# A change to a kernel

A Trainium2 kernel in raw Bass. Each change is traced through the code before it is run; then its result is given, and at the end why.

## The inputs

From the reference program:

~~~python
kernel_name = 'mk_macaron_d1_jaxref_r8_d34b66'
~~~

The reference program's inputs, by name, type and shape:

~~~text
L0_attn_hidden_states: float32 [1, 2048, 512]
L0_attn_Wq: float32 [4096, 512]
L0_attn_Wk: float32 [1024, 512]
L0_attn_Wv: float32 [1024, 512]
L0_attn_Wo: float32 [512, 4096]
L0_attn_Wg: float32 [4096, 512]
L0_attn_Win: float32 [32, 512]
L0_attn_dt_bias: float32 [32]
L0_attn_A_log_bias: float32 [32]
L0_attn_gnorm_w: float32 [128]
L0_ffn_router_weight: float32 [64, 512]
L0_ffn_router_bias: float32 [64]
L0_ffn_expert_bias: float32 [64, 512]
~~~

## The kernel

This version passes the check below. Parts that the changes do not touch are left out, as marked.

~~~python
from contextlib import ExitStack
import numpy as np
import concourse.bass as bass
from concourse import mybir
F32 = mybir.dt.float32
BF16 = mybir.dt.bfloat16
ALU = mybir.AluOpType
ACT = mybir.ActivationFunctionType
AX = mybir.AxisListType
P = 128
HID = 512
KT = HID // P
H, KVH = 32, 8
G = H // KVH
L = 2048
NCH = L // P
BLK = 4
TB = BLK * P
NB = L // TB
NE = 64
# ... lines 21 to 26 left out
NFILL = 2 + 2 * G
PEEL = 3
# ... lines 29 to 35 stand in the diff
LO_POOL = {n: HI[n][:1] for n in HI}
# ... lines 37 to 48 left out
def z_turn(n, last=False):
# ... lines 50 to 53 left out
    b, item = divmod(use, NFILL)
    return FILL_BANK[item] if b else (item + 2) % 3
def out_bank(n, last):
    return OUT_BANK_END[n] if last and n in OUT_BANK_END else OUT_BANK[(n + 2) % BLK]
# ... lines 58 to 61 left out
def build(nc, x, cos, sin, masks, wall, rwt, rb, eb2, wint, dtb, alog, gn, out):
    rows_dram = nc.dram_tensor("rows_dram", (NCH, KVH, GW), F32).ap()
    with ExitStack() as ctx:
        def sb(name, shape, dt=F32):
            return ctx.enter_context(nc.sbuf_tensor(name, shape, dt))
# ... lines 67 to 70 left out
            def at(self, g, idx):
                assert self.base + idx >= 0 or (isinstance(g, int) and g * self.per + self.base + idx >= 0), "waits are above zero"
                return g * self.per + (self.base + idx + 1)
        ACC = sb("ACC", [P, NCH, HID])
# ... lines 75 to 86 left out
        DT = sb("DT", [P, NCH * H])
        DCH = sb("DCH", [P, NCH * H])
        NG = sb("NG", [P, NCH * H])
        ROWS = sb("ROWS", [P, 2, GW])
        AFTER = sb("AFTER", [P, P])
        IDF = sb("IDF", [P, P])
        IDB = sb("IDB", [P, P], BF16)
        HALF = sb("HALF", [P, G])
        EPSC = sb("EPSC", [P, G])
        GNH = sb("GNH", [P, 1])
        RWT = sb("RWT", [P, KT, NE])
# ... lines 98 to 110 stand in the diff
            return BANK[1] if f < NB else BANK[3]
        def mix(f, i):
            return BANK[2 + i] if f < NB else BANK[(2, 6, 4, 5)[i]]
        def xn(f, i):
            return XN[:, f % 2, i, :] if f < NB else TXN[:, (f - NB) % 3, i, :]
        def xnt(f, i):
            return XNT[:, i, :] if f < NB else TXNT[:, i, :]
        def memory(stack, tensors):
            return [stack.enter_context(nc.sbuf_tensor(name, shape, dt)) for name, shape, dt in tensors]
# ... lines 120 to 126 stand in the diff
        WVF = sb("WVF", [P, G, P])
# ... lines 128 to 130 left out
        SS = sb("SS", [P, G])
# ... lines 132 to 165 left out
        out_free = Sem("out_free", NCH, free=1)
# ... lines 167 to 204 left out
        f_mv, f_ve, f_rstd, f_nmr = ([Sem(f"{n}{w}", 1) for w in range(2)] for n in ("f_mv", "f_ve", "f_rstd", "f_nmr"))
# ... lines 206 to 212 stand in the diff
        f_tp2, f_xth, f_xtl = (Sem(n, 4) for n in ("f_tp2", "f_xth", "f_xtl"))
        d_dot, d_x, d_abs, d_e, d_e2, d_g, d_cum, d_exp, d_wj, d_turned, d_rows = (Sem(n, 1) for n in (
            "d_dot", "d_x", "d_abs", "d_e", "d_e2", "d_g", "d_cum", "d_exp", "d_wj", "d_turned", "d_rows"))
        d_sent, after_ready = Sem("d_sent"), Sem("after_ready")
# ... lines 217 to 223 stand in the diff
        block = ctx.enter_context(nc.Block())
# ... lines 225 to 232 left out
        def tab(T, g, n):
            at = n % NCH * H + n // NCH * G
# ... lines 235 to 251 stand in the diff
                             else wall[bass.ds(g, 1), i].rearrange("a p n -> (a p) n")).then_inc(w_landed[i % 2].sem, 16)
            def load_rows(g, n):
                at = g + n // NCH
                if n >= 2:
                    sp.wait_ge(decay_ready.sem, decay_ready.at(g, n - 2))
# ... lines 257 to 270 left out
            def step(g, n, last):
                if not (last and n >= NCH - 3):
                    load_rows(g, n + 3)
                for i in weights_at(LOADS, n, last):
# ... lines 275 to 281 stand in the diff
                step(KVH - 1, n, True)
            for k in range(NB - 1):
                sp.wait_ge(f_acc.sem, f_acc.at(NB + k, 3))
                sp.dma_start(out[k], ACC[:, k * BLK:(k + 1) * BLK, :]).then_inc(out_sent.sem, 16)
            for i in range(BLK):
                if i < 2:
                    sp.wait_ge(f_acc.sem, f_acc.at(2 * NB - 1, i))
                else:
                    sp.wait_ge(f_end.sem, f_end.at(0, i - 2))
                sp.dma_start(out[NB - 1][:, i, :], ACC[:, (NB - 1) * BLK + i, :]).then_inc(out_sent.sem, 16)
            sp.wait_ge(out_sent.sem, 16 * (NB - 1 + BLK))
# ... lines 293 to 339 stand in the diff
                if 2 <= f < NB:
                    pe.wait_ge(f_xtl.sem, f_xtl.at(f - 2, i))
# ... lines 342 to 351 left out
        def act_turned(act, f, chunks=range(BLK)):
            for i in chunks:
                act.wait_ge(f_tp.sem, f_tp.at(f, i))
                if f > NB:
                    act.wait_ge(f_lg.sem, f_lg.at(f - 1, 0))
                nc.scalar.activation(xnt(f, i), (BANK[0] if f == NB else mix(f, i))[:, :], ACT.Copy).then_inc(f_xnt.sem, 1)
        def pe_logits(pe, f, chunks=range(BLK)):
# ... lines 359 to 367 left out
            if BLK - 1 in chunks:
# ... lines 369 to 374 stand in the diff
            for i in range(BLK):
                ins = nc.vector.max(MX[:, i, :], LG[:, i, :])
            ins.then_inc(f_mx.sem, 1)
            dve.wait_ge(f_mx.sem, f_mx.at(f, 0))
            nc.vector.tensor_scalar(NM[:, :], MX[:, :, 0], -1.0, None, ALU.mult).then_inc(f_nm.sem, 1)
            for i in range(BLK):
                ins = nc.vector.match_replace(MR[:, i, :], MX[:, i, :], LG[:, i, :], -3.0e38)
# ... lines 382 to 414 stand in the diff
            ins.then_inc(f_wt.sem, 1)
        def act_weights(act, f):
            act.wait_ge(f_wt.sem, f_wt.at(f, 0))
            nc.scalar.activation(WT[:, :, :], turned(f)[:, 0:256].bitcast(BF16).rearrange("p (b t) -> p b t", b=BLK),
                                 ACT.Copy).then_inc(f_wtc.sem, 1)
        def pe_mix(pe, f):
            pe.wait_ge(f_wtc.sem, f_wtc.at(f, 0))
# ... lines 422 to 445 stand in the diff
                                               ALU.mult, ALU.add).then_inc(f_ax.sem, 1)
        def pool_sum(pool, f, i):
            pool.wait_ge(f_ax.sem, f_ax.at(f, i))
            A = chunks_of(f)
            nc.gpsimd.tensor_tensor(A[:, i, :], A[:, i, :], xn(f, i), ALU.add).then_inc(f_acc.sem, 1)
        def dve_last(dve, f, chunks):
# ... lines 452 to 455 left out
            for i in chunks:
                dve.wait_ge(f_ax.sem, f_ax.at(f, i))
                dve.wait_ge(f_mix.sem, f_mix.at(f, i))
                nc.vector.tensor_tensor(A[:, i, :], A[:, i, :], mix(f, i)[:, :], ALU.add).then_inc(f_end.sem, 1)
        def pe_turn2(pe, f):
            for i in range(BLK):
# ... lines 462 to 470 stand in the diff
                for k in range(KT):
                    ins = mm3(DOTS[:, (f * BLK + i) * H:(f * BLK + i + 1) * H],
                              XTH[:, k, tok:tok + P], XTL[:, k, tok:tok + P], WINH[:, k, :], WINL[:, k, :],
                              k == 0, k == KT - 1)
            ins.then_inc(d_dot.sem, 1)
        def act_turned2(act, f):
            for i in range(BLK):
                act.wait_ge(f_tp2.sem, f_tp2.at(f, i))
                nc.scalar.activation(XTH[:, :, f * TB + i * P:f * TB + (i + 1) * P],
                                     mix(f, i)[:, :].rearrange("p (k t) -> p k t", k=KT), ACT.Copy).then_inc(f_xth.sem, 1)
        def dve_turned2(dve, f):
            for i in range(BLK):
                dve.wait_ge(f_xth.sem, f_xth.at(f, i))
                tok = f * TB + i * P
# ... lines 485 to 529 stand in the diff
                ins = nc.tensor.matmul(B_T[:, j * BH:(j + 1) * BH], lhs, GF[:, f * BH:(f + 1) * BH], start=True, stop=True)
            ins.then_inc(d_cum.sem, 1)
        def act_sums(act, f):
            act.wait_ge(d_cum.sem, d_cum.at(f, 0))
            nc.scalar.activation(NG[:, f * BH:(f + 1) * BH], B_T[:, 0:BH], ACT.Copy, scale=-1.0)
            for j, dst in enumerate((EG, WJ, DCH)):
                ins = nc.scalar.activation(dst[:, f * BH:(f + 1) * BH], B_T[:, j * BH:(j + 1) * BH], ACT.Exp)
            ins.then_inc(d_exp.sem, 1)
        def pe_rows(pe, f):
            pe.wait_ge(d_exp.sem, d_exp.at(f, 0))
            if f:
                pe.wait_ge(d_rows.sem, d_rows.at(f - 1, 0))
            nc.tensor.transpose(B_T[:, 3 * BH:4 * BH], NG[:, f * BH:(f + 1) * BH], IDF[:, :]).then_inc(d_turned.sem, 1)
        def act_rows(act, f):
            act.wait_ge(d_turned.sem, d_turned.at(f, 0))
            nc.scalar.activation(NGT[:, f, :], B_T[:, 3 * BH:4 * BH], ACT.Copy).then_inc(d_rows.sem, 1)
        def pool_wj(pool, f):
            cols = slice(f * BH, (f + 1) * BH)
            pool.wait_ge(d_exp.sem, d_exp.at(f, 0))
            nc.gpsimd.tensor_tensor(WJ[:, cols], WJ[:, cols], DT[:, cols], ALU.mult).then_inc(d_wj.sem, 1)
        @block.tensor
# ... lines 551 to 573 stand in the diff
# ... lines 574 to 582 left out
            def fill(g, b, item, n, fresh, gw):
# ... lines 584 to 604 left out
                else:
                    t = t0 + (item - PG) * P
                    for k in range(KT):
# ... lines 608 to 610 left out
# ... lines 611 to 616 stand in the diff
# ... lines 617 to 669 left out
            def project_out(g, n, last=False):
# ... lines 671 to 681 left out
                for h in range(G):
# ... lines 683 to 686 left out
# ... lines 687 to 698 stand in the diff
            def step(g, n, last):
                b, s = divmod(n, BLK)
                def slot(x):
                    if x in filled(n, last):
                        fill(g, b + 1, filled(n, last)[x], n, b == NB - 1, g + 1)
                if not (last and n == NCH - 1):
# ... lines 705 to 710 stand in the diff
                    pe_turn(pe, NB, (n - NCH + 4,))
# ... lines 712 to 726 left out
                if last and n == NCH - 1:
# ... lines 728 to 734 stand in the diff
                step(KVH - 1, n, True)
# ... lines 736 to 751 left out
# ... lines 752 to 758 stand in the diff
            def split_hi(g, i):
                act.wait_ge(w_landed[i % 2].sem, g * (NPIECE // 2 * 16) + (i // 2 + 1) * 16)
                nc.scalar.activation(WH[:, i, :], STAGE[:, i % 2, :], ACT.Copy).then_inc(wh_ready.sem, 1)
# ... lines 762 to 792 left out
            def keys_hi(g, b):
                act.wait_ge(kt_full.sem, kt_full.at(g, b))
                act.wait_ge(cs_full.sem, cs_full.at(g, cs_event(4 * (b - 1) - 1)))
                nc.scalar.activation(KDH[:, b % 2, :], B_T[:, :], ACT.Copy).then_inc(kdh_ready.sem, 1)
# ... lines 797 to 808 left out
            def wv_hi(g, n):
                if n % NCH == NCH - 1:
                    return
                act.wait_ge(wvf_ready.sem, wvf_ready.at(g, cs_event(n)))
                act.wait_ge(cs_full.sem, cs_full.at(g, cs_event(n - 1)))
                nc.scalar.activation(WVH[:, :], WVF[:, :, :].rearrange("p h e -> p (h e)"), ACT.Copy).then_inc(wvh_ready.sem, 1)
# ... lines 815 to 820 left out
            def square(g, n):
# ... lines 822 to 826 left out
                for h in range(G):
                    ins = nc.scalar.activation(YF[:, h * P:(h + 1) * P], B_PV[:, h * P:(h + 1) * P], ACT.Square,
                                               scale=float(P) ** -0.5, accum_out=SS[:, h:h + 1])
                ins.then_inc(ss_ready.sem, 1)
            def zt_hi(g, n):
# ... lines 832 to 869 stand in the diff
# ... lines 870 to 875 left out
            def step(g, n, last):
# ... lines 877 to 908 left out
                if n:
# ... lines 910 to 916 stand in the diff
                if n % NCH == 2:
# ... lines 918 to 923 stand in the diff
                    slot("B")
# ... lines 925 to 930 stand in the diff
                    slot("C")
                if s == 1 and now:
                    slot("B")
# ... lines 934 to 946 stand in the diff
                step(KVH - 1, n, True)
# ... lines 948 to 956 stand in the diff
        @block.gpsimd
        def _(pool):
# ... lines 959 to 963 left out
            def split_lo(g, i):
                pool.wait_ge(wh_ready.sem, wh_ready.at(g, i))
                nc.gpsimd.tensor_tensor(WL[:, i, :], STAGE[:, i % 2, :], WH[:, i, :], ALU.subtract).then_inc(wl_of(i)[0].sem, 1)
# ... lines 967 to 1001 left out
            def inv_rms(g, n):
                pool.wait_ge(ss_ready.sem, ss_ready.at(g, n))
                nc.gpsimd.tensor_tensor(RM[:, :], SS[:, :], EPSC[:, :], ALU.add).then_inc(rm_ready.sem, 1)
                pool.wait_ge(rm_ready.sem, rm_ready.at(g, n))
                pool.wait_ge(z_ready.sem, z_ready.at(g, n - 1))
# ... lines 1007 to 1027 stand in the diff
            mask_rows(0, 0)
# ... lines 1029 to 1032 left out
            def step(g, n, last):
# ... lines 1034 to 1049 left out
                if s < 2 and now:
# ... lines 1051 to 1059 stand in the diff
                    wv_lo(g, n + 1)
# ... lines 1061 to 1068 left out
                if last and n == NCH - 2:
# ... lines 1070 to 1076 stand in the diff
                step(KVH - 1, n, True)
# ... lines 1078 to 1083 left out
        def _(dve):
# ... lines 1085 to 1113 stand in the diff
            def times_cos(g, b, j, use):
# ... lines 1115 to 1140 left out
            def keys_lo(g, b):
                dve.wait_ge(kdh_ready.sem, kdh_ready.at(g, b))
                dve.wait_ge(cs_full.sem, cs_full.at(g, cs_event(4 * (b - 1) - 1)))
                nc.vector.tensor_tensor(KDL[:, b % 2, :], B_T[:, :], KDH[:, b % 2, :], ALU.subtract).then_inc(turn_free.sem, 1)
# ... lines 1145 to 1204 left out
            def add_out(g, n, last=False):
                dve.wait_ge(out_full.sem, out_full.at(g, n))
                nc.vector.tensor_tensor(ACC[:, n % NCH, :], ACC[:, n % NCH, :], RING[out_bank(n, last)][:, :], ALU.add).then_inc(out_free.sem, 1)
            for item in range(NFILL):
                use = use_of(0, item)
                if item - 2 in (1, 2):
# ... lines 1211 to 1218 stand in the diff
                    silu2(0, 0, item - PG, use)
# ... lines 1220 to 1222 left out
            def step(g, n, last):
# ... lines 1224 to 1233 left out
                def next_lo():
                    for i in weights_at(LO_DVE, n, last):
# ... lines 1236 to 1241 stand in the diff
                    add(FILLS[0]["C"])
# ... lines 1243 to 1245 left out
                if s != 2 and n >= PEEL:
# ... lines 1247 to 1254 stand in the diff
                combine(g, n)
# ... lines 1256 to 1260 left out
                if s < 2 and now:
                    add(now["A"])
# ... lines 1263 to 1270 stand in the diff
                if s == 1 and n >= PEEL:
# ... lines 1272 to 1279 left out
                if n % NCH != 2:
# ... lines 1281 to 1287 stand in the diff
                step(KVH - 1, n, True)
# ... lines 1289 to 1310 left out
    masks = np.concatenate([(t[:, None] > t[None, :]), (t[:, None] <= t[None, :]), (t[:, None] == t[None, :])], 1).astype(f)
# ... lines 1312 to 1318 left out
    cos, sin, masks = constants()
# ... lines 1320 to 1332 left out
        "eb2": np.concatenate([a["expert_bias"]] * 2, 0), "wint": by_tile(a["Win"]), "dtb": rep(a["dt_bias"]),
# ... lines 1334 to 1342 left out
~~~

## The check

Each version is built for the chip and then run in the instruction-level simulator with its race detector on. The run must end, and the outputs must be finite and agree with the reference within bounds. A version can fail by a data race, a semaphore race, a deadlock, NaN or inf, wrong values, a read of memory that it has not written, or a refusal by the build. The simulator fills memory that was never written with NaN and refuses most reads of bytes that still belong to an earlier tile.

## Change 1, to the kernel above

~~~diff
--- before.py
+++ after.py
@@ -29,7 +29,7 @@
 FILLS = {0: {"A": 0, "B": 1, "C": 2}, 1: {"A": 3, "B": 4, "C": 5}, 2: {"A": 6, "B": 7}, 3: {"A": 8, "B": 9}}
 FILL_BANK = (0, 1, 2, 1, 0, 1, 2, 0, 2, 1)
 OUT_BANK = (0, 2, 1, 2)
-OUT_BANK_END = {10: 1, 11: 2, 12: 1, 13: 2, 14: 1, 15: 1}
+OUT_BANK_END = {10: 0, 11: 1, 12: 0, 13: 1, 14: 0, 15: 0}
 AFTER_FILL = {0: 3, 1: 2, 3: 2, 5: 2, 7: 3, 8: 2}
 AFTER_FILL_PEELED = {0: 3, 1: 3, 2: 3, 3: 2, 4: 4, 5: 2, 6: 4, 7: 3}
 HI = {9: (0, 1), 10: (2, 3), 11: (4, 5), 12: (6, 7), 13: (8, 9), 17: (10, 11), 18: (12, 13)}
@@ -98,13 +98,13 @@
         RB = sb("RB", [P, NE])
         EBH = sb("EBH", [P, HID], BF16)
         EBL = sb("EBL", [P, HID], BF16)
-        BS = sb("BS", [P, 2, BLK, 6])
-        MV = sb("MV", [P, 2, BLK, 2])
-        VE = sb("VE", [P, 2, BLK])
-        RSTD = sb("RSTD", [P, 2, BLK])
-        NMR = sb("NMR", [P, 2, BLK])
+        BS = sb("BS", [P, 2, 2, BLK, 6])
+        MV = sb("MV", [P, 2, 2, BLK, 2])
+        VE = sb("VE", [P, 2, 2, BLK])
+        RSTD = sb("RSTD", [P, 2, 2, BLK])
+        NMR = sb("NMR", [P, 2, 2, BLK])
         BANK = [ctx.enter_context(nc.psum_tensor(f"B{i}", [P, 512], F32)) for i in range(8)]
-        RING = (BANK[0], BANK[1], BANK[3])
+        RING = (BANK[1], BANK[3], BANK[0])
         B_S, B_PV, B_IN, B_CS, B_T = BANK[2], *BANK[4:8]
         LOGITS, DOTS = BANK[0], BANK[6]
         def turned(f):
@@ -120,7 +120,7 @@
         with ExitStack() as over:
             MASKS, ONES, DTB, ALOG, SPD, GF, NGT = memory(over, (
                 ("MASKS", [P, 3, P], F32), ("ONES", [P, P], F32), ("DTB", [P, H], F32), ("ALOG", [P, H], F32),
-                ("SPD", [P, 2, 7, BLK * H], F32), ("GF", [P, NCH * H], F32), ("NGT", [P, NB, P], F32)))
+                ("SPD", [P, 7, 2 * BLK * H], F32), ("GF", [P, NCH * H], F32), ("NGT", [P, NB, P], F32)))
         PF = sb("PF", [P, GW])
         PH = sb("PH", [P, 2, GW], BF16)
         PL = sb("PL", [P, 2, GW], BF16)
@@ -206,7 +206,7 @@
         f_bs, f_xn = ([Sem(f"{n}{w}", 4) for w in range(2)] for n in ("f_bs", "f_xn"))
         f_tp, f_xnt, f_lg, f_mx, f_mr, f_nm, f_ex = (Sem(n, k) for n, k in (
             ("f_tp", 4), ("f_xnt", 4), ("f_lg", 1), ("f_mx", 1), ("f_mr", 1), ("f_nm", 1), ("f_ex", 1)))
-        f_gate, f_l = Sem("f_gate", 9), Sem("f_l", 1)
+        f_gate, f_l, f_s8, f_ws = Sem("f_gate", 7), Sem("f_l", 1), Sem("f_s8", 1), Sem("f_ws", 1)
         f_wt, f_wtc, f_mix, f_ax, f_acc = (Sem(n, k) for n, k in (
             ("f_wt", 1), ("f_wtc", 1), ("f_mix", 4), ("f_ax", 4), ("f_acc", 4)))
         f_end = Sem("f_end", 4)
@@ -217,7 +217,8 @@
         d_series = Sem("d_series", 13)
         a_ready = Sem("a_ready")
         x_landed = [Sem(f"x_landed{i}") for i in range(NB)]
-        c_landed = Sem("c_landed")
+        x0_landed = [Sem(f"x0_landed{i}") for i in range(BLK)]
+        id_landed, router_landed, c_landed = Sem("id_landed"), Sem("router_landed"), Sem("c_landed")
         rope_landed = Sem("rope_landed")
         out_sent = Sem("out_sent")
         const_pool, const_dve, const_act = Sem("const_pool"), Sem("const_dve"), Sem("const_act")
@@ -235,17 +236,21 @@
             return T[:, at + g * G:at + (g + 1) * G] if isinstance(g, int) else T[:, bass.ds(g * G + at, G)]
         @block.sync
         def _(sp):
-            for k in range(NB):
+            for i in range(BLK):
+                sp.dma_start(ACC[:, i, :], x[0][:, i, :]).then_inc(x0_landed[i].sem, 16)
+            sp.dma_start(IDF[:, :], masks[:, 2 * P:3 * P]).then_inc(id_landed.sem, 16)
+            sp.dma_start(RWT[:, :, :], rwt).then_inc(router_landed.sem, 16)
+            sp.dma_start(RB[:, :], rb).then_inc(router_landed.sem, 16)
+            sp.dma_start(ACC[:, BLK:2 * BLK, :], x[1]).then_inc(x_landed[1].sem, 16)
+            for dst, src in ((MASKS[:, :, :], masks), (EBF[:, :], eb2), (WINF[:, :, :], wint), (DTB[:, :], dtb),
+                             (ALOG[:, :], alog), (GN[:, :], gn)):
+                sp.dma_start(dst, src).then_inc(c_landed.sem, 16)
+            for k in range(2, NB):
                 sp.dma_start(ACC[:, k * BLK:(k + 1) * BLK, :], x[k]).then_inc(x_landed[k].sem, 16)
-                if k == 0:
-                    for dst, src in ((MASKS[:, :, :], masks), (IDF[:, :], masks[:, 2 * P:3 * P]), (RWT[:, :, :], rwt),
-                                     (RB[:, :], rb), (EBF[:, :], eb2), (WINF[:, :, :], wint), (DTB[:, :], dtb),
-                                     (ALOG[:, :], alog), (GN[:, :], gn)):
-                        sp.dma_start(dst, src).then_inc(c_landed.sem, 16)
             sp.dma_start(COS[:, :], cos).then_inc(rope_landed.sem, 16)
             sp.dma_start(SIN[:, :], sin).then_inc(rope_landed.sem, 16)
             def load_piece(g, i, before):
-                if not (isinstance(g, int) and i < 2):
+                if g or i >= 2:
                     signal, k = wl_of((i - 2) % NPIECE)
                     sp.wait_ge(signal.sem, signal.at(before if i < 2 else g, k))
                 sp.dma_start(STAGE[:, i % 2, :], wall[g, i] if isinstance(g, int)
@@ -275,7 +280,7 @@
                     load_piece(g + 1 if n >= PEEL else g, i, g)
             for n in range(PEEL):
                 step(0, n, False)
-            with sp.Fori(0, KVH - 1) as g:
+            for g in range(KVH - 1):
                 for n in steps(False):
                     step(g, n, False)
             for n in steps(True):
@@ -293,47 +298,52 @@
         def chunks_of(f):
             return ACC[:, f % NB * BLK:(f % NB + 1) * BLK, :]
         def dve_stats(dve, w, f, chunks=range(BLK)):
-            if w == 0 and f < NB:
+            if w == 0 and 0 < f < NB:
                 dve.wait_ge(x_landed[f].sem, 16)
-            if w == 1:
-                dve.wait_ge(f_acc.sem, f_acc.at(f, 3))
-            if f:
-                dve.wait_ge(f_nmr[w].sem, f_nmr[w].at(f - 1, 0))
+            if f >= 2:
+                dve.wait_ge(f_nmr[w].sem, f_nmr[w].at(f - 2, 0))
             A = chunks_of(f)
             for i in chunks:
+                if w == 0 and f == 0:
+                    dve.wait_ge(x0_landed[i].sem, 16)
+                if w == 1:
+                    dve.wait_ge(f_acc.sem, f_acc.at(f, i))
                 if f >= NB:
                     dve.wait_ge(out_free.sem, out_free.at(KVH - 1, (f - NB) * BLK + i))
-                nc.vector.bn_stats(BS[:, w, i, :], A[:, i, :]).then_inc(f_bs[w].sem, 1)
+                nc.vector.bn_stats(BS[:, w, f % 2, i, :], A[:, i, :]).then_inc(f_bs[w].sem, 1)
             if BLK - 1 not in chunks:
                 return
             dve.wait_ge(f_bs[w].sem, f_bs[w].at(f, BLK - 1))
             for i in range(BLK):
-                ins = nc.vector.bn_aggr(MV[:, w, i, :], BS[:, w, i, :])
+                ins = nc.vector.bn_aggr(MV[:, w, f % 2, i, :], BS[:, w, f % 2, i, :])
             ins.then_inc(f_mv[w].sem, 1)
         def pool_rstd(pool, w, f):
             pool.wait_ge(f_mv[w].sem, f_mv[w].at(f, 0))
-            if f:
-                pool.wait_ge(f_xn[w].sem, f_xn[w].at(f - 1, 3))
-            nc.gpsimd.tensor_tensor(VE[:, w, :], MV[:, w, :, 1], EPSC[:, :], ALU.add)
-            nc.gpsimd.tensor_scalar(NMR[:, w, :], MV[:, w, :, 0], -1.0, None, ALU.mult).then_inc(f_ve[w].sem, 1)
+            if f >= 2:
+                pool.wait_ge(f_xn[w].sem, f_xn[w].at(f - 2, 3))
+            nc.gpsimd.tensor_tensor(VE[:, w, f % 2, :], MV[:, w, f % 2, :, 1], EPSC[:, :], ALU.add)
+            nc.gpsimd.tensor_scalar(NMR[:, w, f % 2, :], MV[:, w, f % 2, :, 0], -1.0, None, ALU.mult).then_inc(f_ve[w].sem, 1)
             pool.wait_ge(f_ve[w].sem, f_ve[w].at(f, 0))
-            nc.gpsimd.tensor_tensor(RSTD[:, w, :], VE[:, w, :], HALF[:, 0:BLK], ALU.pow).then_inc(f_rstd[w].sem, 1)
+            nc.gpsimd.tensor_tensor(RSTD[:, w, f % 2, :], VE[:, w, f % 2, :], HALF[:, 0:BLK], ALU.pow).then_inc(f_rstd[w].sem, 1)
             pool.wait_ge(f_rstd[w].sem, f_rstd[w].at(f, 0))
-            nc.gpsimd.tensor_tensor(NMR[:, w, :], NMR[:, w, :], RSTD[:, w, :], ALU.mult).then_inc(f_nmr[w].sem, 1)
+            nc.gpsimd.tensor_tensor(NMR[:, w, f % 2, :], NMR[:, w, f % 2, :], RSTD[:, w, f % 2, :], ALU.mult).then_inc(f_nmr[w].sem, 1)
         def act_normalise(act, w, f, chunks=range(BLK)):
             act.wait_ge(f_nmr[w].sem, f_nmr[w].at(f, 0))
             if w == 1:
-                act.wait_ge(f_ax.sem, f_ax.at(f, 3))
-            elif 2 <= f < NB:
-                act.wait_ge(f_tp2.sem, f_tp2.at(f - 2, 3))
+                act.wait_ge(f_lg.sem, f_lg.at(min(f + 1, NB - 1), 0))
+                if f:
+                    act.wait_ge(f_tp2.sem, f_tp2.at(f - 1, 3))
             elif f >= NB + 3:
                 act.wait_ge(f_acc.sem, f_acc.at(f - 3, 3))
             elif f >= NB:
                 act.wait_ge(ring_full.sem, ring_full.at(KVH - 1, use_of(NB - 1, NFILL - 1)))
+            elif f >= 2:
+                act.wait_ge(f_acc.sem, f_acc.at(f - 2, 3))
             A = chunks_of(f)
             for i in chunks:
-                nc.scalar.activation(xn(f, i), A[:, i, :], ACT.Identity, bias=NMR[:, w, i:i + 1],
-                                     scale=RSTD[:, w, i:i + 1]).then_inc(f_xn[w].sem, 1)
+                into = xnt(f, i) if w else xn(f, i)
+                nc.scalar.activation(into, A[:, i, :], ACT.Identity, bias=NMR[:, w, f % 2, i:i + 1],
+                                     scale=RSTD[:, w, f % 2, i:i + 1]).then_inc(f_xn[w].sem, 1)
         def pe_turn(pe, f, chunks=range(BLK)):
             for i in chunks:
                 pe.wait_ge(f_xn[0].sem, f_xn[0].at(f, i))
@@ -369,6 +379,8 @@
                 ins.then_inc(f_lg.sem, 1)
         def dve_gate(dve, f):
             dve.wait_ge(f_lg.sem, f_lg.at(f, 0))
+            if f == 0:
+                dve.wait_ge(router_landed.sem, 32)
             nc.vector.tensor_tensor(LG[:, :, :], LOGITS[:, 0:BLK * NE].rearrange("p (b e) -> p b e", b=BLK),
                                     RB[:, None, :].broadcast_to([P, BLK, NE]), ALU.add).then_inc(f_l.sem, 1)
             dve.wait_ge(f_l.sem, f_l.at(f, 0))
@@ -382,33 +394,31 @@
             ins.then_inc(f_mr.sem, 1)
             dve.wait_ge(f_mr.sem, f_mr.at(f, 0))
             nc.vector.tensor_tensor(MK[:, :, :], LG[:, :, :], MR[:, :, :], ALU.not_equal).then_inc(f_gate.sem, 1)
+            dve.wait_ge(f_ex.sem, f_ex.at(f, 0))
+            nc.vector.reciprocal(RC[:, :], SUM[:, :]).then_inc(f_gate.sem, 1)
             dve.wait_ge(f_gate.sem, f_gate.at(f, 0))
-            dve.wait_ge(f_ex.sem, f_ex.at(f, 0))
-            nc.vector.tensor_reduce(SUM[:, :], EX[:, :, :], AX.X, ALU.add).then_inc(f_gate.sem, 1)
             nc.vector.tensor_tensor(WU[:, :, :], MK[:, :, :], EX[:, :, :], ALU.mult).then_inc(f_gate.sem, 1)
             dve.wait_ge(f_gate.sem, f_gate.at(f, 1))
-            nc.vector.reciprocal(RC[:, :], SUM[:, :]).then_inc(f_gate.sem, 1)
-            dve.wait_ge(f_gate.sem, f_gate.at(f, 2))
-            nc.vector.tensor_reduce(S8[:, :], WU[:, :, :], AX.X, ALU.add).then_inc(f_gate.sem, 1)
+            nc.vector.tensor_scalar(HRC[:, :], RC[:, :], 0.5, None, ALU.mult).then_inc(f_gate.sem, 1)
             dve.wait_ge(f_gate.sem, f_gate.at(f, 3))
-            nc.vector.tensor_scalar(HRC[:, :], RC[:, :], 0.5, None, ALU.mult).then_inc(f_gate.sem, 1)
-            dve.wait_ge(f_gate.sem, f_gate.at(f, 5))
             nc.vector.tensor_tensor(WN[:, :, :], WU[:, :, :], HRC[:, :, None].broadcast_to([P, BLK, NE]), ALU.mult).then_inc(f_gate.sem, 1)
-            nc.vector.tensor_tensor(WS[:, f % 2, :], S8[:, :], HRC[:, :], ALU.mult)
-            dve.wait_ge(f_gate.sem, f_gate.at(f, 6))
+            dve.wait_ge(f_gate.sem, f_gate.at(f, 4))
             if f:
                 dve.wait_ge(f_wt.sem, f_wt.at(f - 1, 0))
             nc.vector.tensor_copy(WHL[:, :, 0:NE], WN[:, :, :]).then_inc(f_gate.sem, 1)
-            dve.wait_ge(f_gate.sem, f_gate.at(f, 7))
+            dve.wait_ge(f_gate.sem, f_gate.at(f, 5))
             nc.vector.tensor_tensor(WHL[:, :, NE:2 * NE], WN[:, :, :], WHL[:, :, 0:NE], ALU.subtract).then_inc(f_gate.sem, 1)
+            nc.vector.tensor_reduce(S8[:, :], WU[:, :, :], AX.X, ALU.add).then_inc(f_s8.sem, 1)
+            dve.wait_ge(f_s8.sem, f_s8.at(f, 0))
+            nc.vector.tensor_tensor(WS[:, f % 2, :], S8[:, :], HRC[:, :], ALU.mult).then_inc(f_ws.sem, 1)
         def act_exp(act, f):
             act.wait_ge(f_nm.sem, f_nm.at(f, 0))
             act.wait_ge(f_l.sem, f_l.at(f, 0))
             for i in range(BLK):
-                ins = nc.scalar.activation(EX[:, i, :], LG[:, i, :], ACT.Exp, bias=NM[:, i:i + 1])
+                ins = nc.scalar.activation(EX[:, i, :], LG[:, i, :], ACT.Exp, bias=NM[:, i:i + 1], accum_out=SUM[:, i:i + 1])
             ins.then_inc(f_ex.sem, 1)
         def pe_weights(pe, f):
-            pe.wait_ge(f_gate.sem, f_gate.at(f, 8))
+            pe.wait_ge(f_gate.sem, f_gate.at(f, 6))
             WTP = turned(f)[:, 0:256].bitcast(BF16)
             for i in range(BLK):
                 ins = nc.tensor.transpose(WTP[:, i * P:(i + 1) * P], WHL[:, i, :], IDB[:, :])
@@ -422,24 +432,15 @@
             for i in range(BLK):
                 if (f + 1) % NB:
                     pe.wait_ge(f_xnt.sem, f_xnt.at(f + 1, i))
+                elif f < NB:
+                    pe.wait_ge(f_xtl.sem, f_xtl.at(f - 1, i))
                 if f == 2 * NB - 1:
                     pe.wait_ge(f_ax.sem, f_ax.at(f - 1, i))
                 nc.tensor.matmul(mix(f, i)[:, :], WT[:, i, :], EBH[:, :], start=True, stop=False)
                 nc.tensor.matmul(mix(f, i)[:, :], WT[:, i, :], EBL[:, :], start=False, stop=True).then_inc(f_mix.sem, 1)
-        def dve_add(dve, f):
-            A = chunks_of(f)
-            for i in range(BLK):
-                dve.wait_ge(f_ax.sem, f_ax.at(f, i))
-                dve.wait_ge(f_mix.sem, f_mix.at(f, i))
-                nc.vector.tensor_tensor(A[:, i, :], A[:, i, :], mix(f, i)[:, :], ALU.add).then_inc(f_acc.sem, 1)
-        def dve_scaled(dve, f):
-            A = chunks_of(f)
-            dve.wait_ge(f_xn[0].sem, f_xn[0].at(f, 3))
-            for i in range(BLK):
-                nc.vector.scalar_tensor_tensor(A[:, i, :], xn(f, i), WS[:, f % 2, i:i + 1], A[:, i, :],
-                                               ALU.mult, ALU.add).then_inc(f_ax.sem, 1)
         def dve_mixed(dve, f, chunks=range(BLK)):
             dve.wait_ge(f_xn[0].sem, f_xn[0].at(f, 3))
+            dve.wait_ge(f_ws.sem, f_ws.at(f, 0))
             for i in chunks:
                 dve.wait_ge(f_mix.sem, f_mix.at(f, i))
                 nc.vector.scalar_tensor_tensor(xn(f, i), xn(f, i), WS[:, f % 2, i:i + 1], mix(f, i)[:, :],
@@ -462,9 +463,11 @@
                 pe.wait_ge(f_xn[1].sem, f_xn[1].at(f, i))
                 pe.wait_ge(f_acc.sem, f_acc.at(f, i))
                 for k in range(KT):
-                    ins = nc.tensor.transpose(mix(f, i)[:, k * P:(k + 1) * P], XN[:, f % 2, i, k * P:(k + 1) * P], IDF[:, :])
+                    ins = nc.tensor.transpose(mix(f, i)[:, k * P:(k + 1) * P], XNT[:, i, k * P:(k + 1) * P], IDF[:, :])
                 ins.then_inc(f_tp2.sem, 1)
         def pe_dt(pe, f):
+            if f == NB - 1:
+                pe.wait_ge(d_x.sem, d_x.at(0, 0))
             for i in range(BLK):
                 pe.wait_ge(f_xtl.sem, f_xtl.at(f, i))
                 tok = f * TB + i * P
@@ -485,45 +488,47 @@
                 nc.vector.tensor_tensor(XTL[:, :, tok:tok + P], mix(f, i)[:, :].rearrange("p (k t) -> p k t", k=KT),
                                         XTH[:, :, tok:tok + P], ALU.subtract).then_inc(f_xtl.sem, 1)
         BH = BLK * H
-        SPX, SPA, SPE, SP2, SPR, SPS, SPY = (SPD[:, :, i, :] for i in range(7))
+        SPX, SPA, SPE, SP2, SPR, SPS, SPY = (SPD[:, i, :] for i in range(7))
         def by_head(T):
-            return T[:, None, :].broadcast_to([P, BLK, H])
+            return T[:, None, :].broadcast_to([P, 2 * BLK, H])
         def rows(ap):
-            return ap.rearrange("p (c h) -> p c h", c=BLK)
-        def dve_dt_in(dve, f):
-            dve.wait_ge(d_dot.sem, d_dot.at(f, 0))
-            nc.vector.tensor_tensor(rows(SPX[:, f % 2]), rows(DOTS[:, f * BH:(f + 1) * BH]), by_head(DTB), ALU.add).then_inc(d_x.sem, 1)
-            dve.wait_ge(d_x.sem, d_x.at(f, 0))
-            nc.vector.scalar_tensor_tensor(SPA[:, f % 2], SPX[:, f % 2], -1.0, SPX[:, f % 2], ALU.mult, ALU.max).then_inc(d_abs.sem, 1)
-        def act_dt_exp(act, f):
-            act.wait_ge(d_abs.sem, d_abs.at(f, 0))
-            nc.scalar.activation(SPE[:, f % 2], SPA[:, f % 2], ACT.Exp, scale=-1.0).then_inc(d_e.sem, 1)
-        def dve_dt(dve, f):
-            dve.wait_ge(d_e.sem, d_e.at(f, 0))
-            nc.vector.tensor_scalar(SP2[:, f % 2], SPE[:, f % 2], 2.0, None, ALU.add).then_inc(d_e2.sem, 1)
-            dve.wait_ge(d_e2.sem, d_e2.at(f, 0))
-            nc.vector.reciprocal(SPR[:, f % 2], SP2[:, f % 2]).then_inc(d_series.sem, 1)
-            x_, e, r, y, p, s = (T[:, f % 2] for T in (SPX, SPE, SPR, SPY, SP2, SPS))
-            cols = slice(f * BH, (f + 1) * BH)
-            dve.wait_ge(d_series.sem, d_series.at(f, 0))
-            nc.vector.tensor_tensor(s, e, r, ALU.mult).then_inc(d_series.sem, 1)
-            nc.vector.tensor_scalar(x_, x_, 0.0, None, ALU.max)
-            dve.wait_ge(d_series.sem, d_series.at(f, 1))
-            nc.vector.tensor_tensor(y, s, s, ALU.mult).then_inc(d_series.sem, 1)
-            dve.wait_ge(d_series.sem, d_series.at(f, 2))
-            nc.vector.tensor_scalar(p, y, 1.0 / 17, None, ALU.mult).then_inc(d_series.sem, 1)
+            return ap.rearrange("p (c h) -> p c h", c=2 * BLK)
+        def pair(T, q):
+            return T[:, 2 * q * BH:2 * (q + 1) * BH]
+        def dve_dt_in(dve, q):
+            dve.wait_ge(d_dot.sem, d_dot.at(2 + q, 0))
+            nc.vector.tensor_tensor(rows(SPX), rows(pair(DOTS, q)), by_head(DTB), ALU.add).then_inc(d_x.sem, 1)
+            dve.wait_ge(d_x.sem, d_x.at(q, 0))
+            nc.vector.scalar_tensor_tensor(SPA, SPX, -1.0, SPX, ALU.mult, ALU.max).then_inc(d_abs.sem, 1)
+        def act_dt_exp(act, q):
+            act.wait_ge(d_abs.sem, d_abs.at(q, 0))
+            if q:
+                act.wait_ge(d_g.sem, d_g.at(q - 1, 0))
+            nc.scalar.activation(SPE, SPA, ACT.Exp, scale=-1.0).then_inc(d_e.sem, 1)
+        def dve_dt(dve, q):
+            dve.wait_ge(d_e.sem, d_e.at(q, 0))
+            nc.vector.tensor_scalar(SP2, SPE, 2.0, None, ALU.add).then_inc(d_e2.sem, 1)
+            dve.wait_ge(d_e2.sem, d_e2.at(q, 0))
+            nc.vector.reciprocal(SPR, SP2).then_inc(d_series.sem, 1)
+            dve.wait_ge(d_series.sem, d_series.at(q, 0))
+            nc.vector.tensor_tensor(SPS, SPE, SPR, ALU.mult).then_inc(d_series.sem, 1)
+            nc.vector.tensor_scalar(SPX, SPX, 0.0, None, ALU.max)
+            dve.wait_ge(d_series.sem, d_series.at(q, 1))
+            nc.vector.tensor_tensor(SPY, SPS, SPS, ALU.mult).then_inc(d_series.sem, 1)
+            dve.wait_ge(d_series.sem, d_series.at(q, 2))
+            nc.vector.tensor_scalar(SP2, SPY, 1.0 / 17, None, ALU.mult).then_inc(d_series.sem, 1)
             for i, d in enumerate((15, 13, 11, 9, 7, 5, 3)):
-                dve.wait_ge(d_series.sem, d_series.at(f, 3 + i))
-                nc.vector.scalar_tensor_tensor(p, p, 1.0 / d, y, ALU.add, ALU.mult).then_inc(d_series.sem, 1)
-            dve.wait_ge(d_series.sem, d_series.at(f, 10))
-            nc.vector.scalar_tensor_tensor(p, p, 1.0, s, ALU.add, ALU.mult).then_inc(d_series.sem, 1)
-            dve.wait_ge(d_series.sem, d_series.at(f, 11))
-            nc.vector.scalar_tensor_tensor(DT[:, cols], p, 2.0, x_, ALU.mult, ALU.add).then_inc(d_series.sem, 1)
-            dve.wait_ge(d_series.sem, d_series.at(f, 12))
+                dve.wait_ge(d_series.sem, d_series.at(q, 3 + i))
+                nc.vector.scalar_tensor_tensor(SP2, SP2, 1.0 / d, SPY, ALU.add, ALU.mult).then_inc(d_series.sem, 1)
+            dve.wait_ge(d_series.sem, d_series.at(q, 10))
+            nc.vector.scalar_tensor_tensor(SP2, SP2, 1.0, SPS, ALU.add, ALU.mult).then_inc(d_series.sem, 1)
+            dve.wait_ge(d_series.sem, d_series.at(q, 11))
+            nc.vector.scalar_tensor_tensor(pair(DT, q), SP2, 2.0, SPX, ALU.mult, ALU.add).then_inc(d_series.sem, 1)
+            dve.wait_ge(d_series.sem, d_series.at(q, 12))
             dve.wait_ge(a_ready.sem, 1)
-            nc.vector.scalar_tensor_tensor(rows(GF[:, cols]), rows(DT[:, cols]), -1.0, by_head(ALOG), ALU.mult, ALU.mult).then_inc(d_g.sem, 1)
+            nc.vector.scalar_tensor_tensor(rows(pair(GF, q)), rows(pair(DT, q)), -1.0, by_head(ALOG), ALU.mult, ALU.mult).then_inc(d_g.sem, 1)
         def pe_sums(pe, f):
-            pe.wait_ge(d_g.sem, d_g.at(f, 0))
+            pe.wait_ge(d_g.sem, d_g.at(f // 2, 0))
             if f:
                 pe.wait_ge(d_rows.sem, d_rows.at(f - 1, 0))
             for j, lhs in enumerate((TRIF, LTF, ONES[:, :])):
@@ -551,23 +556,6 @@
         def _(pe):
             for signal in (cs_full, inter_full, intra_full, kt_full, zt_full, out_full):
                 pe.sem_inc(signal.sem, signal.free)
-            pe.wait_ge(const_dve.sem, 6)
-            pe.wait_ge(const_act.sem, 2)
-            pe_turn(pe, 0)
-            pe_logits(pe, 0)
-            for k in range(NB):
-                if k + 1 < NB:
-                    pe_turn(pe, k + 1)
-                if k >= 2:
-                    pe_sums(pe, k - 2)
-                pe_weights(pe, k)
-                pe_mix(pe, k)
-                if k >= 2:
-                    pe_rows(pe, k - 2)
-                if k + 1 < NB:
-                    pe_logits(pe, k + 1)
-                pe_turn2(pe, k)
-                pe_dt(pe, k)
             def wkt(piece, k):
                 return WH[:, piece, k * P:(k + 1) * P], WL[:, piece, k * P:(k + 1) * P]
             def bank_free(g, n, item, use):
@@ -611,6 +599,28 @@
                         ins = mm3(out_bank[:, :], XTH[:, k, t:t + P], XTL[:, k, t:t + P], WH[:, PG + k, :], WL[:, PG + k, :],
                                   k == 0, k == KT - 1)
                 ins.then_inc(ring_full.sem, 1)
+            pe.wait_ge(id_landed.sem, 16)
+            pe_turn(pe, 0)
+            pe.wait_ge(router_landed.sem, 32)
+            pe_logits(pe, 0)
+            pe_turn(pe, 1)
+            pe.wait_ge(const_dve.sem, 6)
+            pe.wait_ge(const_act.sem, 2)
+            for k in range(NB):
+                if k:
+                    pe_turn2(pe, k - 1)
+                pe_weights(pe, k)
+                if 1 <= k < NB - 1:
+                    pe_turn(pe, k + 1)
+                pe_mix(pe, k)
+                if k + 1 < NB:
+                    pe_logits(pe, k + 1)
+                if k:
+                    pe_dt(pe, k - 1)
+                if k == NB - 1:
+                    pe.wait_ge(f_l.sem, f_l.at(NB - 1, 0))
+                    for item in range(2):
+                        fill(0, 0, item, None, True, 0)
             def turn_keys(g, b):
                 if b:
                     pe.wait_ge(turn_free.sem, turn_free.at(g, k_turn(b) - 1))
@@ -687,12 +697,15 @@
                     c = slice(h * P, (h + 1) * P)
                     ins = mm3(into[:, :], ZTH[:, n % 2, c], ZTL[:, n % 2, c], WH[:, PO + h, :], WL[:, PO + h, :], h == 0, h == G - 1)
                 ins.then_inc(out_full.sem, 1)
-            for item in range(NFILL):
+            pe_turn2(pe, NB - 1)
+            pe_dt(pe, NB - 1)
+            pe_sums(pe, 0)
+            for item in range(2, NFILL):
                 fill(0, 0, item, None, True, 0)
-                if item in (0, 4):
-                    pe_sums(pe, NB - 2 + item // 4)
-                if item in (1, 5):
-                    pe_rows(pe, NB - 2 + item // 4)
+                if item % 2 == 0:
+                    pe_rows(pe, item // 2 - 1)
+                elif item < NFILL - 1:
+                    pe_sums(pe, item // 2)
             pe.wait_ge(d_rows.sem, d_rows.at(NB - 1, 0))
             turn_keys(0, 0)
             scores(0, 0)
@@ -705,6 +718,7 @@
                     scores(g, n + 1)
                 slot("A")
                 if last and n == NCH - 3:
+                    pe.wait_ge(out_free.sem, out_free.at(g, 2 * BLK + 1))
                     pe_turn(pe, NB, (0,))
                 read_state(g, n)
                 if last and n in (NCH - 3, NCH - 2):
@@ -728,7 +742,7 @@
                     pe_logits(pe, NB, (1, 2, 3))
             for n in range(PEEL):
                 step(0, n, False)
-            with pe.Fori(0, KVH - 1) as g:
+            for g in range(KVH - 1):
                 for n in steps(False):
                     step(g, n, False)
             for n in steps(True):
@@ -752,7 +766,10 @@
         def _(act):
             for signal in (decay_ready, ph_ready, qh_ready, ss_ready, sth_ready, wvh_ready):
                 act.sem_inc(signal.sem, signal.free)
-            act.wait_ge(c_landed.sem, 16 * 9)
+            act_normalise(act, 0, 0)
+            act_turned(act, 0)
+            act_normalise(act, 0, 1)
+            act.wait_ge(c_landed.sem, 16 * 6)
             nc.scalar.activation(EBH[:, :], EBF[:, :], ACT.Copy).then_inc(const_act.sem, 1)
             nc.scalar.activation(WINH[:, :, :], WINF[:, :, :], ACT.Copy).then_inc(const_act.sem, 1)
             nc.scalar.activation(ALOG[:, :], ALOG[:, :], ACT.Exp).then_inc(a_ready.sem, 1)
@@ -832,38 +849,38 @@
                 act.wait_ge(zt_full.sem, zt_full.at(g, n))
                 act.wait_ge(out_full.sem, out_full.at(g, n - 2))
                 nc.scalar.activation(ZTH[:, n % 2, :], B_T[:, :], ACT.Copy, scale=GNH[:, 0:1]).then_inc(zth_ready.sem, 1)
-            act_normalise(act, 0, 0)
-            act_turned(act, 0)
-            act_normalise(act, 0, 1)
             for k in range(NB):
                 act_exp(act, k)
-                if k + 1 < NB:
+                if k:
+                    act_normalise(act, 1, k - 1)
+                    act_turned2(act, k - 1)
+                if k == 0:
+                    act_turned(act, 1)
+                act_weights(act, k)
+                if 1 <= k < NB - 1:
                     act_turned(act, k + 1)
-                act_weights(act, k)
-                if k >= 1:
-                    act_dt_exp(act, k - 1)
-                if k >= 2:
-                    act_sums(act, k - 2)
-                    act_rows(act, k - 2)
-                if k:
-                    for i in range(3 * k - 2, 3 * k):
-                        split_hi(0, i)
-                split_hi(0, 3 * k)
-                act_normalise(act, 1, k)
-                act_turned2(act, k)
+                for i in (2 * k, 2 * k + 1):
+                    split_hi(0, i)
                 if k + 2 < NB:
                     act_normalise(act, 0, k + 2)
-            act_dt_exp(act, NB - 1)
+            act_dt_exp(act, 0)
+            act_normalise(act, 1, NB - 1)
+            act_turned2(act, NB - 1)
             for item in range(NFILL):
                 use = use_of(0, item)
+                if item >= 2:
+                    if item % 2 == 0:
+                        act_sums(act, item // 2 - 1)
+                    else:
+                        act_rows(act, item // 2 - 1)
                 if item < PV_:
                     swap(0, 0, item, use)
+                if item == 1:
+                    act_dt_exp(act, 1)
+                    for i in (2 * NB, 2 * NB + 1):
+                        split_hi(0, i)
                 if 0 < item <= PV_:
                     hi(0, 0, item - 1)
-                if item in (0, 4):
-                    act_sums(act, NB - 2 + item // 4)
-                if item in (1, 5):
-                    act_rows(act, NB - 2 + item // 4)
                 if item == PV_:
                     values(0, 0, use)
                 elif item > PV_:
@@ -910,7 +927,8 @@
                     zt_hi(g, n - 1)
                 if s == 1 and now:
                     hi(g, b + 1, back["C"])
-                if nxt:
+                ending = last and n >= NCH - BLK
+                if nxt and not ending:
                     wv_hi(g, n + 1)
                 if n == 0:
                     act.wait_ge(d_sent.sem, 16 * NB)
@@ -918,6 +936,8 @@
                     next_weights()
                 square(g, n)
                 state_hi(g, n)
+                if nxt and ending:
+                    wv_hi(g, n + 1)
                 if n % NCH != 2:
                     next_weights()
                 if s >= 2 and now:
@@ -925,6 +945,8 @@
                 if s == 0 and now:
                     slot("B")
                     hi(g, b + 1, now["A"])
+                if s == 2 and now:
+                    keys_hi(g, b + 1)
                 if not (last and n >= NCH - 2):
                     decay(g, n + 2)
                 if s == 0 and now:
@@ -934,13 +956,11 @@
                     hi(g, b + 1, now["A"])
                 if s == 1 and now:
                     slot("C")
-                if s == 2 and now:
-                    keys_hi(g, b + 1)
                 if last and n == NCH - 2:
                     act_turned(act, NB, (3,))
             for n in range(PEEL):
                 step(0, n, False)
-            with act.Fori(0, KVH - 1) as g:
+            for g in range(KVH - 1):
                 for n in steps(False):
                     step(g, n, False)
             for n in steps(True):
@@ -948,9 +968,11 @@
             act_normalise(act, 0, NB + 1)
             zt_hi(KVH - 1, NCH - 1)
             for f in range(NB, 2 * NB):
-                if f + 1 < 2 * NB:
+                if f == NB:
                     act_turned(act, f + 1)
                 act_exp(act, f)
+                if NB < f < 2 * NB - 1:
+                    act_turned(act, f + 1)
                 act_weights(act, f)
                 if f + 2 < 2 * NB:
                     act_normalise(act, 0, f + 2)
@@ -1007,21 +1029,25 @@
                 nc.gpsimd.tensor_tensor(RR[:, :], RM[:, :], HALF[:, :], ALU.pow).then_inc(rr_ready.sem, 1)
             pool_rstd(pool, 0, 0)
             pool_rstd(pool, 0, 1)
+            pool_rstd(pool, 0, 2)
+            pool_rstd(pool, 0, 3)
             for k in range(NB):
-                if k >= 2:
-                    pool_wj(pool, k - 2)
-                for i in range(max(3 * k - 2, 0), 3 * k + 1):
+                for i in range(BLK):
+                    pool_sum(pool, k, i)
+                pool_rstd(pool, 1, k)
+                pool.wait_ge(f_s8.sem, f_s8.at(min(k + 1, NB - 1), 0))
+                for i in (2 * k, 2 * k + 1):
                     split_lo(0, i)
-                pool_rstd(pool, 1, k)
-                if k + 2 < NB:
-                    pool_rstd(pool, 0, k + 2)
             pool.wait_ge(rope_landed.sem, 32)
             for item in range(PV_):
                 times_sin(0, 0, item)
-                if item in (0, 4):
-                    pool_wj(pool, NB - 2 + item // 4)
+                if item == 1:
+                    for i in (2 * NB, 2 * NB + 1):
+                        split_lo(0, i)
                 if item in (1, 4):
                     lo(0, 0, item - 1)
+            for f in range(NB):
+                pool_wj(pool, f)
             lo(0, 0, PV_ - 1)
             pool.wait_ge(d_wj.sem, d_wj.at(NB - 1, 0))
             pool.wait_ge(after_ready.sem, 1)
@@ -1051,9 +1077,12 @@
                     sine("A")
                 if n % NCH == 2:
                     next_lo()
+                if s == 2:
+                    inv_rms(g, n)
                 if not (last and n >= NCH - 2):
                     mask_rows(g, n + 2)
-                inv_rms(g, n)
+                if s != 2:
+                    inv_rms(g, n)
                 if s == 0 and now:
                     sine("B")
                 if nxt:
@@ -1070,7 +1099,7 @@
                     pool_rstd(pool, 0, NB + 1)
             for n in range(PEEL):
                 step(0, n, False)
-            with pool.Fori(0, KVH - 1) as g:
+            for g in range(KVH - 1):
                 for n in steps(False):
                     step(g, n, False)
             for n in steps(True):
@@ -1085,29 +1114,29 @@
             for signal in (ql2_ready, p_ready, qf_ready, out_free, z_ready, inter_read, st_ready, stl_ready):
                 dve.sem_inc(signal.sem, signal.free)
             dve_stats(dve, 0, 0)
-            dve.wait_ge(c_landed.sem, 16 * 9)
+            dve_stats(dve, 0, 1)
+            dve.wait_ge(c_landed.sem, 16 * 6)
             nc.vector.tensor_copy(IDB[:, :], MASKS[:, 2, :]).then_inc(const_dve.sem, 1)
             nc.vector.tensor_scalar(AFTER[:, :], TRIF, -FAR, FAR, ALU.mult, ALU.add).then_inc(after_ready.sem, 1)
             nc.vector.memset(ONES[:, :], 1.0).then_inc(const_dve.sem, 1)
             nc.vector.tensor_scalar(GNH[:, :], GN[:, :], 0.5, None, ALU.mult).then_inc(const_dve.sem, 1)
+            dve_stats(dve, 0, 2)
+            dve_gate(dve, 0)
             dve.wait_ge(const_act.sem, 2)
             nc.vector.tensor_tensor(EBL[:, :], EBF[:, :], EBH[:, :], ALU.subtract).then_inc(const_dve.sem, 1)
             nc.vector.tensor_tensor(WINL[:, :, :], WINF[:, :, :], WINH[:, :, :], ALU.subtract).then_inc(const_dve.sem, 2)
-            dve_stats(dve, 0, 1)
-            for k in range(NB):
+            dve_stats(dve, 0, 3)
+            dve_mixed(dve, 0)
+            dve_stats(dve, 1, 0)
+            for k in range(1, NB):
                 dve_gate(dve, k)
-                if k:
-                    dve_dt_in(dve, k - 1)
-                dve_scaled(dve, k)
-                dve_add(dve, k)
+                dve_turned2(dve, k - 1)
+                dve_mixed(dve, k)
+                if k == NB - 1:
+                    dve_dt_in(dve, 0)
                 dve_stats(dve, 1, k)
-                if k:
-                    dve_dt(dve, k - 1)
-                if k + 2 < NB:
-                    dve_stats(dve, 0, k + 2)
-                dve_turned2(dve, k)
-            dve_dt_in(dve, NB - 1)
-            dve_dt(dve, NB - 1)
+            dve_dt(dve, 0)
+            dve_turned2(dve, NB - 1)
             dve.wait_ge(rope_landed.sem, 32)
             def rotated(j):
                 return QF[:, j - 1, :] if j else KF[:, :]
@@ -1211,8 +1240,12 @@
                     q_lo(0, 0, item - 2)
                 if item < PV_:
                     times_cos(0, 0, item, use)
+                if item == 1:
+                    dve_dt_in(dve, 1)
                 if 0 < item <= PV_:
                     add_sin(0, 0, item - 1, use - 1)
+                if item == 1:
+                    dve_dt(dve, 1)
                 if item == PV_:
                     v_lo(0, 0, use)
                 elif item > PV_:
@@ -1236,6 +1269,8 @@
                         w_lo(g + 1 if n >= PEEL else g, i)
                 def add(item):
                     add_sin(g, b + 1, item, use(item))
+                if s == 3 and now:
+                    keys_lo(g, b + 1)
                 if nxt:
                     decayed(g, n + 1)
                 if s == 1 and now:
@@ -1247,8 +1282,6 @@
                     add_out(g, n - 3, last)
                 if s == 1 and now:
                     q_lo(g, b + 1, FILLS[0]["B"])
-                if s == 3 and now:
-                    keys_lo(g, b + 1)
                 scale_inter(g, n)
                 if now:
                     slot("A")
@@ -1263,8 +1296,8 @@
                 state_lo(g, n)
                 if last and BLK + 2 <= n < 2 * BLK + 2:
                     dve_stats(dve, 0, NB, (n - BLK - 2,))
-                if last and 2 * BLK + 2 <= n < 3 * BLK + 2:
-                    dve_stats(dve, 0, NB + 1, (n - 2 * BLK - 2,))
+                if last and 2 * BLK + 2 <= n < 3 * BLK:
+                    dve_stats(dve, 0, NB + 1, (2 * (n - 2 * BLK - 2), 2 * (n - 2 * BLK - 2) + 1))
                 if last and n == NCH - 1:
                     add_out(g, NCH - 3, True)
                 gated(g, n)
@@ -1281,7 +1314,7 @@
                     next_lo()
             for n in range(PEEL):
                 step(0, n, False)
-            with dve.Fori(0, KVH - 1) as g:
+            for g in range(KVH - 1):
                 for n in steps(False):
                     step(g, n, False)
             for n in steps(True):
~~~

### Trace

1. Inventory, in diff order.
- `OUT_BANK_END` is renumbered.
- BS, MV, VE, RSTD and NMR gain an `f % 2` slot. `RING` becomes banks (1, 3, 0).
- SPD is reshaped. `f_gate` shrinks to 7 counts; `f_s8` and `f_ws` are new.
- DMA semaphores are split (`x0_landed`, `id_landed`, `router_landed`), with new SP loads. `load_piece` tests `g or i >= 2`.
- Fori becomes a Python loop on every engine.
- Stats, rstd and normalise use the slots, and w = 1 writes XNT.
- The gate is reordered, with SUM from `accum_out`. `pe_mix` gets an `f_xtl` wait.
- `dve_add` and `dve_scaled` are removed. `pe_turn2` reads XNT.
- Softplus runs on pairs.
- The prologues are reordered on all engines.
- Steps move `keys_hi`, `keys_lo`, `wv_hi` and `inv_rms`. Tail `act_turned` moves, and tail stats go two chunks a step.

2. Banks. `OUT_BANK_END` index 1 on the old ring was bank 1; index 0 on the new ring is bank 1. Old index 2 and new index 1 are both bank 3, so the listed outputs keep their banks. Other uses rotate together. Output 9 has `OUT_BANK[(9+2)%4] = 2`, now bank 0, and the tail `pe_turn(pe, NB, (0,))` writes bank 0 at n = 13. The added `pe.wait_ge(out_free.sem, out_free.at(g, 2 * BLK + 1))` waits for output 9. Fill item 8 (index 2, step 11) also uses bank 0. The order of fill and output inside step 11, and the bank wait, are in left-out lines. `add_out(g, n - 3)` reads output 9 in step 12, so an item 8 placed after it would have to wait on a later DVE step; output 9 therefore follows item 8.

3. Loads. `c_landed` has six DMAs and both waits ask for 96. `router_landed` has two and both waits ask for 32. These are full totals; the Trainium skill's DMA page warns that a lower wait on a semaphore shared by DMAs in flight can pass before an earlier DMA has fully landed. IDF is waited by PE, RWT by PE, RB by `dve_gate` at f = 0. ACC chunks 0 to 3 use `x0_landed[i]`. `const_dve` still totals 1+1+1+1+2 = 6, waited before the first `pe_weights`, which uses IDB. DVE runs `dve_gate(0)` before waiting on `const_act`; ACT reaches `act_exp(0)` after only `c_landed`. No cycle.

4. Stats slots. `dve_stats(0, 2)` rewrites BS slot 0 after `f_nmr[0].at(0, 0)`, which follows Pool's reads of MV slot 0. `pool_rstd(0, 2)` rewrites VE/NMR slot 0 after `f_xn[0].at(0, 3)`. The same holds for f = 3 with 1, and f = 5 with 3.

5. Gate counts. Increments: MK 0, RC 1, WU 2, HRC 3, WN 4, WHL high 5, WHL low 6. WU waits 0 and `f_ex`; HRC waits 1; WN waits 3, which covers WU; the copy waits 4; the subtraction waits 5; `pe_weights` waits 6. S8 reads WU after count 3. WS waits `f_s8`. `act_exp(f+1)` rewrites SUM and EX after `f_nm(f+1)`, issued once DVE had waited for RC and WU.

6. WS is now the last write of the gate, so does each reader wait? `dve_mixed` waits `f_ws`. `dve_last` has hidden lines 452 to 455 that are unchanged and so cannot name the new `f_ws`. Its waits are `f_ax.at(f, i)` and `f_mix.at(f, i)`, and the SP tail uses f_end for chunks 2 and 3. With per = 4, `f_ax.at(7, 2)` needs mixed chunks 0 and 1 counted first, so a `dve_mixed(7, ...)` must precede it on DVE, and its `f_ws` wait covers WS.

7. XNT now has two kinds of contents. `act_normalise(1, k-1)` overwrites turned tile k after `f_lg.at(min(f + 1, NB - 1), 0)`, f = k-1, which is logits k. For f = 3 the value clamps to logits 3, and `f_tp2.at(2, 3)` covers the previous transposes. `act_turned(k+1)` overwrites the normalised chunk: `f_tp(k+1, i)` follows `pe.wait_ge(f_xtl.sem, f_xtl.at(f - 2, i))` with f-2 = k-1, which follows `pe_turn2(k-1)` on chunk i. At k = 0, `act_exp(0)` already implies logits 0 done.

8. Banks 2 to 5. `pe_mix(0)` waits `f_xnt(1, i)`, so `pe_turn(1)` has been evacuated; `pe_turn2(0)` waits `f_acc(0, i)`, after `dve_mixed` read mix 0; `pe_turn(2)` waits `f_xtl(0, i)`. At k = 3 no turn 4 exists, and the new `elif` waits `f_xtl(2, i)`. XN: `act_normalise(0, k+2)` waits `f_acc(k, 3)`, after `pool_sum` read it.

9. Early fills at k = 3: item 0 has ring index 2, bank 0 = LOGITS, after `f_l(3)`; item 1 is bank 1, after `pe_mix(3)` waited `f_wtc(3)`. Item 2 is bank 3, after `pe_dt(3)` waited `f_xtl(3, i)`. Hidden weight waits need pieces 0 and 1, split by Pool after `f_s8(1)`, long past.

10. Prologue cycle check. Pool k = 0: sums 0, rstd, then `f_s8(1)`. `dve_gate(1)` needs `act_exp(1)`, after `act_normalise(0, 2)`, which needs `f_acc(0, 3)`, before Pool's wait. Pieces 2 and 3 on ACT at k = 1 need only split_lo 0 and 1. k = 2 and k = 3 repeat this. `dve_stats(1, 3)` needs `pool_sum(3)`, from `dve_mixed(3)`. ACT's `act_dt_exp(0)` needs `dve_dt_in(0)`, before that stats call. Pieces total 8 + 2 = 10, as before.

11. Softplus pairs. `dve_dt_in(0)` waits dot 2, and `pe_dt(3)` waits `d_x(0)`, so PE never writes bank 6 while DVE reads it. Pair 1 waits dot 3. Series counts: 0 to 2, then 3, seven more to 10, 11 and 12: thirteen. SPE is rewritten after `d_g(0)`; SPA after `d_e(0)` was waited. SPD stays 7 x 256 = 1792 floats.

12. Fill loop: PE does rows 0 to 3 after items 2, 4, 6, 8 and sums 1 to 3 after 3, 5, 7. ACT does sums at the start of 2, 4, 6, 8 and rows at 3, 5, 7, 9. Each ACT wait names a PE action after the preceding fill, which needs ring banks freed by items three earlier. `pe_sums(2)` needs `d_g(1)`, from DVE item 1. Pool's `pool_wj(3)` needs ACT item 8; nothing printed makes ACT items 5 to 8 wait on Pool's last `lo`.

13. Overlay: PF covers MASKS and ONES, now read until sums 3. `mask_rows` follows `d_wj(3)`, which follows `d_exp(3)`. GF and NGT live later than before; NGT's later overwrite is guarded by the `d_sent` wait at n = 0. Buffers on lines 128 to 130 are unseen, a remaining risk for gate items 6 to 9.

14. Unrolled groups: `load_piece` skips the wait only for g = 0, i < 2, the first use of STAGE. Later integer groups keep it. `tab` and `at` take integers.

15. Steps. `keys_hi` now precedes `decay(n+2)`, and decay serves a later chunk. `inv_rms` at s = 2 waits `square(n)`, which ACT issues before `decay(n+2)`, so it does not need the mask moved behind it. `wv_hi` in the ending precedes no consumer of its own step. Tail stats at n = 10, 11 need outputs 4 to 7, added by step 10. In the tail, `act_exp(f)` before `act_turned(f+1)` likely adds no cycle: both follow logits f.

16. Weighing: no fault closes on the printed lines. The riskiest new access is the normalised tile in XNT, closed by `act.wait_ge(f_lg.sem, f_lg.at(min(f + 1, NB - 1), 0))` and the `f_xtl` wait in `pe_turn`. Doubt remains over hidden overlay buffers and step ordering. The forecast is a pass.

Verdict before the run: it passes the check (chance of passing: 77 in 100).

### Result

The version passed the check. It also gave the right result on a Trainium2 chip.

## Why change 1 passed

A near version failed with a data race:

~~~text
PsumBankConflict: PSUM bank conflict (core 0): DVE READ(B6) and the earlier PE WRITE(B6) both use PSUM bank 6, partitions 0-31, and nothing orders them: the earlier instruction is PE instruction #346 and engine DVE is only synchronized with PE instructions through #320.
Prior Instruction I-1034 :  PE Matmult out=[dt.float32@B6_set+320:[[512, 128], [1, 32]]] in=[dt.bfloat16@WINL_set:[[128, 128], [1, 32]], dt.bfloat16@XTH_set+1280:[[8192, 128], [1, 128]]] start_tensor_calc=False stop_tensor_calc=False tile_size=(128, 128) tile_position=(0, 0) 
[cut]
~~~

From that version to this one:

~~~diff
--- before.py
+++ after.py
@@ -467,4 +467,6 @@
                 ins.then_inc(f_tp2.sem, 1)
         def pe_dt(pe, f):
+            if f == NB - 1:
+                pe.wait_ge(d_x.sem, d_x.at(0, 0))
             for i in range(BLK):
                 pe.wait_ge(f_xtl.sem, f_xtl.at(f, i))
@@ -495,5 +497,5 @@
             return T[:, 2 * q * BH:2 * (q + 1) * BH]
         def dve_dt_in(dve, q):
-            dve.wait_ge(d_dot.sem, d_dot.at(2 * q + 1, 0))
+            dve.wait_ge(d_dot.sem, d_dot.at(2 + q, 0))
             nc.vector.tensor_tensor(rows(SPX), rows(pair(DOTS, q)), by_head(DTB), ALU.add).then_inc(d_x.sem, 1)
             dve.wait_ge(d_x.sem, d_x.at(q, 0))
~~~

The easiest place to break was PSUM bank 6. `DOTS` is `BANK[6]`: `pe_dt` fills it for one f at a time, while `dve_dt_in` now reads two f's at once. The rule, from the message and the skill's PSUM page, is that two engines may not use one bank and quadrant unordered, even at disjoint columns.

The near version waited `d_dot.at(2 * q + 1, 0)`, which for q = 0 is f = 1. DVE issues `dve_turned2(2)` before `dve_dt_in(0)`, and that releases `pe_dt(2)` to write while DVE reads. The message fits: column 320 is (2*4+2)*32 and XTH offset 1280 is 2*512+2*128, so the write is f = 2, i = 2. The read covers only columns 0 to 255 and is likely the `SPX` addition, the DVE instruction not being named.

`d_dot.at(2 + q, 0)` makes q = 0 wait for f = 2; q = 1 waits for f = 3 in both versions. The other side, `pe.wait_ge(d_x.sem, d_x.at(0, 0))`, holds `pe_dt(3)`. The printed order holds it as well: `pe_dt(3)` waits `f_xtl.at(3, 0)`, which `dve_turned2(dve, NB - 1)` raises after `dve_dt(dve, 0)` has waited for `d_e`. Leaving out only that `d_x` wait is not run.

The trace in hindsight. The forecast was right. Step 11 decided it, quoting both ends of the bank 6 order, though it missed that `f_xtl.at(3, 0)` already puts `pe_dt(3)` after the pair 0 read. Its "PE never writes bank 6 while DVE reads it" is supported for `pe_dt` only; later writes through `B_CS` are left out.

Step 3 is false in "ACT reaches act_exp(0) after only c_landed": `act_normalise(act, 0, 0)`, `act_turned(act, 0)` and `act_normalise(act, 0, 1)` come first, with waits on `f_nmr` and `f_tp`. The producers precede on DVE, Pool and PE, so no cycle arises.

Step 15's "`wv_hi` in the ending precedes no consumer of its own step" is not supported: under `if nxt:` Pool's printed step n calls `wv_lo(g, n + 1)`, whose body is left out.

Steps 2, 6, 9, 12, 13 and 15 rested partly on left-out lines: the output 9 order, `dve_last`, the fill waits, Pool's `lo`, the overlay layout and `wv_lo`. The pass settles these for the check, and the chip gave the right result.

To carry over. When a consumer is widened to read several producers' parts of one PSUM bank, check which later producer its wait still leaves free to write that bank, even at other columns. Then check what holds the next writer until the read is done.
